# A change to a kernel

A Trainium2 kernel in raw Bass. Each change is traced through the code before it is run; then its result is given, and at the end why.

## The inputs

From the reference program:

~~~python
kernel_name = 'mk_flamingo_gated_d2_seqx_r8_3b70f5'
~~~

The reference program's inputs, by name, type and shape:

~~~text
x: float32 [32, 128, 128]
ctx_1024: float32 [32, 128, 128]
g_xattn: float32 [2]
g_ffn: float32 [2]
L0_xattn_ifgate_w: float32 [16, 384]
L0_xattn_ifgate_b: float32 [16]
L0_xattn_outnorm_w: float32 [128]
L0_ffn_W1: float32 [512, 128]
L0_ffn_b1: float32 [512]
L0_ffn_W2: float32 [128, 512]
L0_ffn_b2: float32 [128]
L1_ffn_gate_weight: float32 [8, 128]
L1_ffn_w1: float32 [8, 512, 128]
L1_ffn_b1: float32 [8, 512]
L1_ffn_w2: float32 [8, 128, 512]
L1_ffn_b2: float32 [8, 128]
~~~

## The kernel

This version passes the check below. Parts that the changes do not touch are left out, as marked.

~~~python
import math
from contextlib import ExitStack
import concourse.bass as bass
import concourse.mybir as mybir
F32 = mybir.dt.float32
BF16 = mybir.dt.bfloat16
I16 = mybir.dt.int16
I32 = mybir.dt.int32
U32 = mybir.dt.uint32
ALU = mybir.AluOpType
ACT = mybir.ActivationFunctionType
AX = mybir.AxisListType.X
P = 128
B = 32
D = 128
NH, DH = 8, 16
HID = 512
NC = HID // P
E = 8
G4 = B // 4
TOK = B * P
KTH = 4 * 128 * 6
MAGIC = 12582912.0
BIG = 1e30
LN_EPS, NORM_EPS, BACKEND_EPS = 1e-5, 1e-6, 5e-5
GATE_CAP = 15.0
VW = DH + 1
HALF = P // 2
QC = P // 2
LAG = 4
EACH = 2
NSTEP = HALF + LAG
RTW = QC + 1
GROUPS = (NSTEP - LAG + EACH - 1) // EACH
PAIRS = NSTEP // 2
MOVE = 4
MOVES = HALF // MOVE
JB = 7
TURNS = (QC + JB - 1) // JB
RADIX = 3.8
LN_R = math.log(RADIX)
UP_W, DIAG_W, MEET_W = 1.079, 0.5395, 1.5
SLACK = 0.41
LOG_A = 2.0 / (2.0 ** 23 * math.log2(RADIX))
LOG_B = 2.0 * (HALF - 0.5 + (0.043 - 127.0) / math.log2(RADIX))
XCUTS = [(512, 1024), (1024, 2048), (2048, 3072), (3072, 4096)]
SHIFT = [31] + [29 - 2 * n for n in range(15)] + [0]
ROUNDS = len(SHIFT)
NS = 2
def program(nc, x, ctx_, g_x, g_f, if_w, if_b, on_w, a_w1, a_b1, a_w2, a_b2, gate_w, m_w1, m_b1, m_w2, m_b2, out):
    with ExitStack() as stack:
        def sb(name, shape, dt=F32):
            return stack.enter_context(nc.sbuf_tensor(name, shape, dt))
        def sem(name):
            return stack.enter_context(nc.semaphore(name))
# ... lines 56 to 59 left out
        A = sb("A", [P, 16384])
# ... lines 61 to 63 left out
        PS = stack.enter_context(nc.psum_tensor("PS", [P, 8, 512], F32))
        xn = xn_w1[:].rearrange("p (b d) -> p b d", b=B)
        kT = kT_w2
        qTm = A[:, 0:8192].rearrange("p (r c) -> p r c", r=2)
        bmask = A[:, 8192:9216].bitcast(BF16).rearrange("p (k h t) -> p k h t", k=4, h=4)
# ... lines 69 to 71 left out
        av_part = A[:, 15360:16384].bitcast(BF16).rearrange("p (w g t) -> p w g t", w=2, g=G4)
# ... lines 73 to 76 left out
        decay = [t.rearrange("p (s c) -> p s c", s=2) for t in (Bm[:, 8704:9728], A[:, 13312:14336])]
        smat = A[:, 10240:12288].rearrange("p (n s c) -> p n s c", n=2, s=2)
        mblk = Bm[:, 10752:12800].bitcast(BF16).rearrange("p (g h t) -> p g h t", g=G4, h=4)
# ... lines 80 to 116 left out
        identb = sb("identb", [P, P], BF16)
# ... lines 118 to 124 left out
        selb = slab2[:, 0:256].bitcast(BF16).rearrange("p (k t) -> p k t", k=4)
# ... lines 126 to 137 left out
        tgr = sb("tgr", [P, 4])
        tg = sb("tg", [P, 4])
# ... lines 140 to 146 left out
        sums = Bm[:, 6656:7680].rearrange("p (n t) -> p n t", n=2)
# ... lines 148 to 185 left out
        S = {n: sem(n) for n in (
# ... lines 187 to 206 left out
        def bank(n, a=0, b=512):
            return PS[:, n, a:b]
        def bankb(n):
            return PS[:, n, 0:256].bitcast(BF16)
        bias_bank_b = PS[:, 6, :].bitcast(BF16)
        def g4(ap, g):
            return ap[:, 4 * g:4 * g + 4]
        def four(ap):
            return ap.rearrange("p (k t) -> p k t", k=4)
        def rep(ap, n):
            return ap.unsqueeze(1).to_broadcast([ap.shape[0], n, ap.shape[1]])
        def kept(m):
            return oall[:, 4 * (m % 4):4 * (m % 4) + 4, :].rearrange("p b (s w) -> p (b s) w", s=2)
        def heads(m):
            return kept(m).rearrange("p n (j w) -> p n j w", j=4)
        def by_head(ap):
            return ap.rearrange("p (n j w) -> p n j w", j=4, w=DH)
        def spread_out(f):
            return f.rearrange("p (n j) -> p n j", j=4).unsqueeze(3).to_broadcast([P, 8, 4, DH])
        def last(ap, n):
            return ap.unsqueeze(2).to_broadcast([ap.shape[0], ap.shape[1], n])
        def raw_load(sp, n):
            if n >= 4:
                sp.wait_ge(S["raw_turned"], n - 3)
            if n < E:
                dst, src = four(wraw[:, n % 4, :]), m_w1[n].rearrange("(c p) d -> p c d", c=NC)
            else:
                dst, src = wraw[:, n % 4, :], m_w2[n - E]
            sp.dma_start(dst, src).then_inc(raw_in[n % 4], 16)
        def weights(n):
            return (w1h, w1l) if n < E else (w2h, w2l)
# ... lines 238 to 271 left out
        def _(pool):
            steps = [0]
            def link(ins):
                steps[0] += 1
                ins.then_inc(S["pool_step"], 1)
                pool.wait_ge(S["pool_step"], steps[0])
            pool.memset(identf[:], 0.0)
            pool.memset(identb[:], 0.0)
            pool.memset(tri[:], 1.0)
            pool.memset(neg[:], 0.0)
            pool.memset(ones[:], 1.0)
            pool.iota(pidx[:, 0:1], [[0, 1]], base=0, channel_multiplier=1)
            pool.iota(hidx[:], [[1, 8]], base=0, channel_multiplier=0)
            pool.iota(iota2[:], [[2, P]], base=0, channel_multiplier=0, allow_small_or_imprecise_dtypes=True)
            link(pool.memset(b2blk[:], 0.0))
            line = [[1, P]]
            pool.affine_select(out=identf[:], in_=identf[:], compare_op=ALU.not_equal, fill=1.0, base=0, pattern=line, channel_multiplier=-1)
            pool.affine_select(out=identb[:], in_=identb[:], compare_op=ALU.not_equal, fill=1.0, base=0, pattern=line, channel_multiplier=-1)
            pool.affine_select(out=tri[:], in_=tri[:], compare_op=ALU.is_ge, fill=0.0, base=0, pattern=line, channel_multiplier=-1)
            pool.affine_select(out=neg[:], in_=neg[:], compare_op=ALU.is_ge, fill=-BIG, base=0, pattern=line, channel_multiplier=-1).then_inc(S["consts_made"], 1)
# ... lines 292 to 296 left out
            pool.wait_ge(S["consts_made"], 1)
            pool.tensor_scalar(identn[:], identb[:], -1.0, 0.0, ALU.mult, ALU.add)
            pool.memset(vaug[:, :, :, DH:VW], 1.0)
            for c in range(4):
# ... lines 301 to 304 left out
            def chain(ins, m, i):
                ins.then_inc(S["onto_step"], 1)
                pool.wait_ge(S["onto_step"], m * 6 + i)
            def normed(m):
                pool.wait_ge(S["roots_ready"], m + 1)
                f = lambda k: fin[:, k, 32 * m:32 * m + 32]
                t = osq[:, m % 2]
                chain(pool.tensor_tensor(f(2), f(0), f(0), ALU.mult), m, 1)
                chain(pool.tensor_tensor(f(2), f(2), f(1), ALU.mult), m, 2)
                chain(pool.tensor_scalar(f(2), f(2), -0.5, 1.5, ALU.mult, ALU.add), m, 3)
                chain(pool.tensor_tensor(f(0), f(0), f(2), ALU.mult), m, 4)
                chain(pool.tensor_tensor(by_head(t), heads(m)[:, :, :, 0:DH], spread_out(f(0)), ALU.mult), m, 5)
                chain(pool.tensor_tensor(four(t), four(t), rep(onw_b[:], 4), ALU.mult), m, 6)
            def onto(m):
                pool.tensor_tensor(g4(xs, m), g4(xs, m), four(osq[:, m % 2]), ALU.add).then_inc(S["x2_ready"], 1)
# ... lines 320 to 337 left out
            pool.wait_ge(S["xq_ready"], 4)
            pool.tensor_tensor(xs[:], xs[:], rep(ab2_b[:], B), ALU.add).then_inc(S["b2_added"], 1)
            pool.wait_ge(S["hq_ready"], G4)
            link(pool.memset(idw, 0.0))
# ... lines 342 to 354 left out
            def low(blk, e, c):
                pool.wait_ge(S["h_gelu"], blk * (E * NC) + (e * NC + c + 5))
                pool.tensor_tensor(hl[:, e % 2, c, :], hf[:, e % 2, c, :], hh[:, e % 2, c, :], ALU.subtract).then_inc(S["h_low_pool"], 1)
            with pool.Fori(0, NS) as blk:
                for e in range(E):
                    for c in range(NC):
                        low(blk, e, c)
            b2f = b2blk[:].rearrange("p k d -> p (k d)")
            pool.wait_ge(S["b2_in"], 16 * 12)
            link(pool.tensor_copy(b2parts, b2f))
            pool.tensor_tensor(b2parts[64:96], b2f[64:96], b2parts[64:96], ALU.subtract).then_inc(S["b2_split"], 1)
        @block.scalar
        def _(act):
            steps = [0]
            def link(ins):
                steps[0] += 1
                ins.then_inc(S["act_step"], 1)
                act.wait_ge(S["act_step"], steps[0])
            def ln(n, halves=(0, 1)):
                for h in halves:
                    act.wait_ge(S["bn_done"], 2 * n + h + 1)
                    if n == 1 and h == 0:
                        w = slice(16 * h, 16 * h + 16)
                        link(act.activation(lnt[:, 5, w], lnt[:, 4, w], ACT.Ln, bias=cst[:, 0:1]))
                        act.activation(lnt[:, 7, w], lnt[:, 5, w], ACT.Exp, scale=-0.5).then_inc(S["ln_sqrt"], 1)
                        continue
                    act.activation(lnt[:, 5, 16 * h:16 * h + 16], lnt[:, 4, 16 * h:16 * h + 16], ACT.Sqrt, bias=cst[:, 0:1]).then_inc(S["ln_sqrt"], 1)
            act.sem_inc(S["h_gelu"], 4)
            act.wait_ge(S["tg_in_ready"], 1)
            act.activation(tg[:], tgr[:], ACT.Tanh).then_inc(S["tg_ready"], 1)
            def keep_ctx(g):
                act.wait_ge(S["c_turned"], g + 1)
                act.activation(kT[:, 512 * g:512 * g + 512], bank(2 + g % 2), ACT.Copy).then_inc(S["k_kept"], 1)
            def keep_queries(g):
                act.wait_ge(S["q_turned"], g + 1)
                for r in range(2):
                    ins = act.activation(qTm[:, r, 512 * g:512 * g + 512], bank(g % 2), ACT.Copy, scale=pm[:, r:r + 1])
                ins.then_inc(S["q_kept"], 1)
            def keep_sums(n):
                act.wait_ge(S["gates_summed"], n + 1)
                act.activation(sums[:, n], bank(4 + n), ACT.Copy).then_inc(S["gates_kept"], 1)
            act.wait_ge(S["power_ready"], 1)
            for g in range(2):
                keep_ctx(g)
            ln(0, (0,))
            for g in range(2, 6):
                keep_ctx(g)
            for g in range(4):
                keep_queries(g)
            for g in range(6, G4):
                keep_ctx(g)
            ln(0, (1,))
            keep_sums(0)
            for g in range(4, G4):
                keep_queries(g)
            keep_sums(1)
            act.wait_ge(S["gates_biased"], 1)
            act.activation(pre, pre, ACT.Tanh, scale=1.0 / GATE_CAP).then_inc(S["gates_capped"], 1)
            act.wait_ge(S["gates_capped"], 1)
            link(act.activation(nlf, pre[:, :, NH:2 * NH], ACT.Exp, scale=-GATE_CAP))
            act.activation(nlf, nlf, ACT.Ln, bias=cst[:, 3:4]).then_inc(S["nlf_ready"], 1)
            act.wait_ge(S["gates_turned"], 2)
            for b in range(B // 2):
                ins = act.activation(square[:, b], cs[:, b, :], ACT.Square, accum_out=aa[:, b:b + 1])
            ins.then_inc(S["csq_done"], 1)
            fl = lambda v, w: v[:, w].rearrange("p g t -> p (g t)")
            for r in range(2):
                for w in range(2):
                    if r == 0:
                        act.wait_ge(S["m_ready" if w else "av_ready"], G4 if w else 2)
                    else:
                        act.wait_ge(S["left_over"], w + 1)
                    act.activation(fl(av_cut, w), fl(av_res if r else av, w), ACT.Copy).then_inc(S["cut_done"], 1)
            act.wait_ge(S["left_over"], 3)
            act.activation(fl(av_part, 0), fl(av_res, 0), ACT.Identity, scale=pm[:, 4:5]).then_inc(S["part_ready"], 1)
            act.preload_act_table_set("natural_log_exp_and_others")
            act.wait_ge(S["m_tok_ready"], 1)
            act.activation(expnm[:], expnm[:], ACT.Exp).then_inc(S["expnm_ready"], 1)
            act.wait_ge(S["scale_ready"], 1)
            act.activation(wtmp[:, 0:HID], w1n, ACT.Identity, scale=qs[:, 2:3], bias=cst[:, 2:3])
            act.activation(wtmp[:, HID:2 * HID], w2n, ACT.Identity, scale=qs[:, 3:4], bias=cst[:, 2:3]).then_inc(S["w_scaled"], 1)
            def weights_exp(b, half):
                act.wait_ge(S["ld_ready"], 2 * b + half + 1)
                if b >= 2:
                    act.wait_ge(S["prod_done"], 2 * b + half - 3)
                act.activation(decay[b % 2][:, half, :], bank(half), ACT.Exp).then_inc(S["exp_done"], 1)
            def keep_turned(b):
                act.wait_ge(S["av_done"], 2 * b + 2)
                if b >= 2:
                    act.wait_ge(S["o_turned"], b - 1)
                act.activation(ot[:, b % 2].rearrange("p m t -> p (m t)"), bank(6, 0, 2 * P), ACT.Copy).then_inc(S["ot_kept"], 1)
            def keep(b):
                act.wait_ge(S["o_turned"], b + 1)
                if b % 4 == 0 and b >= 16:
                    act.wait_ge(S["x2_ready"], b // 4 - 3)
                own = bank(7, 0, 2 * P).rearrange("p (j w) -> p j w", j=NH)[:, :, 0:VW]
                act.activation(oall[:, b % 16, :].rearrange("p (j w) -> p j w", j=NH), own, ACT.Copy).then_inc(S["o_kept"], 1)
            def squares(m):
                if m >= 2:
                    act.wait_ge(S["x2_ready"], m - 1)
                act.wait_ge(S["o_kept"], 4 * m + 4)
                act.activation(by_head(osq[:, m % 2]), heads(m)[:, :, :, 0:DH], ACT.Square).then_inc(S["osq_done"], 1)
            def roots(m):
                act.wait_ge(S["osum_done"], m + 1)
                f = lambda k: fin[:, k, 32 * m:32 * m + 32]
                if m == G4 - 1:
                    act.activation(f(0), f(1), ACT.Sqrt).then_inc(S["roots_ready"], 1)
                    return
                act.activation(f(2), f(1), ACT.Ln).then_inc(S["root_step"], 1)
                act.wait_ge(S["root_step"], m + 1)
                act.activation(f(0), f(2), ACT.Exp, scale=-0.5).then_inc(S["roots_ready"], 1)
            for b in range(B):
                weights_exp(b, 0)
                weights_exp(b, 1)
                if b == 5:
                    act.wait_ge(S["power_ready"], 1)
                    act.activation(pwf[:], iota2[:], ACT.Exp, scale=0.5 * LN_R, bias=cst[:, 4:5]).then_inc(S["powers_made"], 1)
                    act.activation(pwh[:], iota2[:, 0:QC], ACT.Exp, scale=0.5 * LN_R, bias=pm[:, 10:11]).then_inc(S["powers_made"], 1)
                if b % 4 == 3 and b >= 7:
                    roots(b // 4 - 1)
# ... lines 475 to 499 left out
            def scale_x(c):
                if c >= 2:
                    act.wait_ge(S["ln_done"], G4 + 2 * c - 2)
                w = slice(*XCUTS[c])
                act.activation(xqi[:, w], xn_w1[:, w], ACT.Copy, scale=qs[:, 8:9]).then_inc(S["x_scaled"], 1)
# ... lines 505 to 507 left out
            for nb in range(G4):
# ... lines 509 to 516 left out
                act.wait_ge(S["k_less"], nb + 1)
                act.activation(kT[:, 512 * nb:512 * nb + 512], bank(6), ACT.Identity, bias=identf[:, 0:1]).then_inc(S["k_moved"], 1)
            act.preload_act_table_set("sqrt_and_others")
            act.wait_ge(S["scale_ready"], 3)
            for nb in range(G4):
# ... lines 522 to 524 left out
            def norm_column(g):
                act.wait_ge(S["ln_done"], 2 * G4 - 4 + g + 1)
                act.activation(xn[:, 4 * g:4 * g + 4, 0], lnt[:, 6, 4 * g:4 * g + 4], ACT.Copy).then_inc(S["x3_normed"], 1)
            def keep_x3(g):
                act.wait_ge(S["x3T_turned"], g + 1)
                if g >= 2:
                    act.wait_ge(S["dsum_done"], g - 1)
                act.activation(xT2[:, g % 2, :], bank(g % 2), ACT.Copy, scale=-2.0).then_inc(S["x3T_kept"], 1)
            def clip_distances(g):
                act.wait_ge(S["csq_done"], 2)
                act.wait_ge(S["dsum_done"], g + 1)
                for k in range(4):
                    ins = act.activation(dsq[:, 4 * g + k, :], bank(2 + g % 2, P * k, P * k + P), ACT.Relu, bias=aa[:, 4 * g + k:4 * g + k + 1])
                ins.then_inc(S["dsq_act"], 1)
# ... lines 539 to 553 left out
            def pass_edges(e):
                s0, s1 = EACH * e, min(EACH * e + EACH, NSTEP - LAG)
                act.wait_ge(S["row_done"], s1)
                act.activation(rt[HALF:P, s0 + LAG + 1:s1 + LAG + 1, 0], rt[0:HALF, s0 + 1:s1 + 1, QC], ACT.Copy).then_inc(S["edge_kept"], 1)
            def move_codes(m):
                s0 = LAG + MOVE * m
                act.wait_ge(S["code_step"], 2 * (s0 + MOVE))
                act.activation(kb[0:HALF, MOVE * m:MOVE * m + MOVE, QC:P], kb[HALF:P, s0:s0 + MOVE, 0:QC], ACT.Copy).then_inc(S["w_moved"], 1)
# ... lines 562 to 566 left out
            act.wait_ge(S["meet_turned"], 1)
            act.activation(zt[:, 0:HALF], PS[0:HALF, 0, 0:HALF], ACT.Copy).then_inc(S["meet_kept"], 1)
            move_codes(MOVES - 2)
            act.wait_ge(S["meet_turned"], 2)
            act.activation(zt[:, HALF:P], PS[0:HALF, 1, 0:HALF], ACT.Copy).then_inc(S["meet_kept"], 1)
            move_codes(MOVES - 1)
            act.wait_ge(S["crossed"], 1)
            act.activation(ee[B:2 * B, HALF:HALF + 1], crossing[:, 3:4], ACT.Copy, scale=MEET_W).then_inc(S["enter_ready"], 1)
            def high(n):
                act.wait_ge(S["raw_turned"], n + 1)
                act.activation(weights(n)[0][:, n % E], four(bank(4 + n % 4)), ACT.Copy).then_inc(S["raw_kept"], 1)
            def rest(n):
                act.wait_ge(S["w_left"], n + 1)
                act.activation(weights(n)[1][:, n % E], four(bank(4 + n % 4)), ACT.Copy).then_inc(S["w_split"], 1)
# ... lines 581 to 600 left out
            def gelu(blk, e):
                act.wait_ge(S["y_ready"], blk * E + (e + 1))
                for c in range(NC):
                    act.wait_ge(S["h_ready"], blk * (E * NC) + (e * NC + c + 1))
                    b1 = small_t[:, 48 + e * NC + c:49 + e * NC + c]
                    act.activation(hf[:, e % 2, c, :], bank(c), ACT.Gelu_apprx_tanh, bias=b1).then_inc(S["h_gelu"], 1)
            def keep_y(blk, e):
                act.wait_ge(S["y_ready"], blk * E + (e + 3))
                act.activation(ykept[:, bass.ds(blk * (512 * E) + e * 512, 512)], bank(4 + e % 2), ACT.Copy).then_inc(S["y_added"], 1)
# ... lines 610 to 629 left out
        def _(dve):
            steps = [0]
            def link(ins):
                steps[0] += 1
                ins.then_inc(S["dve_step"], 1)
                dve.wait_ge(S["dve_step"], steps[0])
            def ts(out, a, s1, s2, op0, op1=ALU.bypass):
                return dve.tensor_scalar(out, a, s1, s2, op0, op1)
            def ln_stats(n, h):
                w = slice(16 * h, 16 * h + 16)
                t = lambda k: lnt[:, k, w]
                dve.tensor_tensor(t(0), bns[:, w, 1], bns[:, w, 4], ALU.add)
                dve.tensor_tensor(t(1), bns[:, w, 1], bns[:, w, 4], ALU.subtract)
                link(dve.tensor_tensor(t(2), bns[:, w, 2], bns[:, w, 5], ALU.add))
                ts(t(3), t(0), 0.5, None, ALU.mult)
                link(dve.tensor_tensor(t(6), t(1), t(1), ALU.mult))
                link(ts(t(6), t(6), 0.25, None, ALU.mult))
                dve.scalar_tensor_tensor(out=t(4), in0=t(2), scalar=1.0 / D, in1=t(6), op0=ALU.mult, op1=ALU.add).then_inc(S["bn_done"], 1)
            def ln_scales(n, h):
                w = slice(16 * h, 16 * h + 16)
                dve.wait_ge(S["ln_sqrt"], 2 * n + h + 1)
                if n == 1 and h == 0:
                    t, y = lnt[:, 1, w], lnt[:, 7, w]
                    link(dve.tensor_tensor(t, y, y, ALU.mult))
                    link(dve.scalar_tensor_tensor(out=t, in0=lnt[:, 4, w], scalar=LN_EPS, in1=t, op0=ALU.add, op1=ALU.mult))
                    link(ts(t, t, -0.5, 1.5, ALU.mult, ALU.add))
                    link(dve.tensor_tensor(y, y, t, ALU.mult))
                else:
                    link(dve.reciprocal(lnt[:, 7, w], lnt[:, 5, w]))
            def ln_apply(h, src, dst, groups=range(4)):
                for b in range(16 * h + 4 * groups[0], 16 * h + 4 * groups[-1] + 4):
                    ins = ts(dst[:, b, :], src[:, b, :], lnt[:, 3, b:b + 1], lnt[:, 7, b:b + 1], ALU.subtract, ALU.mult)
                    if b % 4 == 3:
                        ins.then_inc(S["ln_done"], 1)
            def norms(h):
                w = slice(16 * h, 16 * h + 16)
                link(dve.tensor_tensor(lnt[:, 6, w], lnt[:, 4, w], lnt[:, 7, w], ALU.mult))
                dve.scalar_tensor_tensor(out=lnt[:, 6, w], in0=lnt[:, 6, w], scalar=-0.5 * D, in1=lnt[:, 7, w], op0=ALU.mult, op1=ALU.mult)
            def ln(n, src, dst, src_ready=None):
                for h in range(2):
                    for b in range(16 * h, 16 * h + 16):
                        if src_ready is not None:
                            src_ready(b)
                        ins = dve.bn_stats(bns[:, b, :], src[:, b, :])
                    link(ins)
                    ln_stats(n, h)
                for h in range(2):
                    ln_scales(n, h)
                    ln_apply(h, src, dst)
            def spread(n):
                dve.wait_ge(S["mm_turned"], n + 1)
                link(dve.tensor_reduce(gq[0:2, 0:1], PS[0:2, 7, 0:P], AX, ALU.max))
                ts(gq[0:2, 2:4], identf[0:2, 0:2], gq[0:2, 0:1], None, ALU.mult).then_inc(S["mm_global"], 1)
                dve.wait_ge(S["mm_spread"], n + 1)
                link(dve.tensor_copy(mm[:, 2:4], bank(7, P, P + 2)))
            def affine(o):
                q = lambda k: qs[:, o + k:o + k + 1]
                link(dve.tensor_tensor(q(0), mm[:, 2:3], mm[:, 3:4], ALU.add))
                link(ts(q(1), q(0), 1.0 / 255.0, 1e-8, ALU.mult, ALU.max))
                link(dve.reciprocal(q(0), q(1)))
                link(ts(q(2), q(0), mm[:, 3:4], MAGIC, ALU.mult, ALU.add))
                link(ts(q(2), q(2), MAGIC, -128.0, ALU.subtract, ALU.add))
                link(ts(q(2), q(2), -128.0, 127.0, ALU.max, ALU.min))
                ts(q(3), q(2), -1.0, 127.0, ALU.mult, ALU.add)
                link(ts(q(2), q(2), -1.0, -128.0, ALU.mult, ALU.add))
# ... lines 695 to 719 left out
            for k in range(4):
                ts(selb[:, k, :], ones[:], pm[:, 6 + k:7 + k], None, ALU.mult)
                ins = ts(bmask[:, k], last(hpos[:, 0:4], P), pm[:, 6 + k:7 + k], None, ALU.mult)
            link(ins)
            dve.memset(gw, 0.0)
            def x_here(b):
                if b % 8 == 0:
                    dve.wait_ge(x_in[b // 8], 16)
            for h in range(2):
# ... lines 729 to 733 left out
                if h == 0:
# ... lines 735 to 737 left out
                    dve.tensor_tensor(gw[:, 1, 0:16], small_t[:, 16:32], small_t[:, 32:48], ALU.add).then_inc(S["small_kept"], 1)
                    dve.tensor_copy(tgr[:, 0:1], tgr[:, 0:1]).then_inc(S["tg_in_ready"], 1)
                ln_scales(0, h)
                ln_apply(h, xs, xn)
# ... lines 742 to 744 left out
            dve.tensor_reduce(mm[:, 0:2], Bm[:, 12800:13824].rearrange("p (w c) -> p w c", w=2), AX, ALU.max,
                              apply_absolute_value=True).then_inc(S["mm_ready"], 1)
            for c in range(2, 4):
                dve.wait_ge(ctx_in[c], 16)
# ... lines 749 to 781 left out
            def left_over(w, r, src):
                dve.wait_ge(S["cut_done"], 2 * r + w + 1)
                dve.scalar_tensor_tensor(out=fl(av_res, w), in0=fl(av_cut, w), scalar=pm[:, 2 + r:3 + r], in1=fl(src, w),
                                         op0=ALU.mult, op1=ALU.add).then_inc(S["left_over"], 1)
            left_over(0, 0, av)
            dve.wait_ge(S["m_ready"], G4)
            left_over(1, 0, av)
            for j in range(2):
                dve.wait_ge(S["m_turned"], j + 1)
                mtok = bank(2 + j).rearrange("p (g s k r h) -> p g s k r h", g=4, s=2, k=4, r=4)
                by_half = lambda v, s: v[:, 16 * j:16 * j + 16, 4 * s:4 * s + 4].rearrange("p (g k) h -> p g k h", g=4)
                for half in range(2):
                    ins = dve.tensor_tensor(by_half(expnm, half), by_half(ncs, half), mtok[:, :, half, :, 0, :], ALU.subtract)
            ins.then_inc(S["m_tok_ready"], 1)
            left_over(0, 1, av_res)
            left_over(1, 1, av_res)
            dve.wait_ge(S["left_over"], 4)
            link(ts(fl(av_part, 1), fl(av_res, 1), pm[:, 4:5], None, ALU.mult))
            for h in range(4):
                ins = ts(mblk[:, :, h, :], av_part[:, 1], hneg[:, h:h + 1], None, ALU.mult)
            ins.then_inc(S["mblk_ready"], 1)
            def weights_of(b, half):
                dve.wait_ge(S["exp_done"], 2 * b + half + 1)
                dve.wait_ge(S["sc_ready"], 2 * b + half + 1)
                if b >= 2:
                    dve.wait_ge(S["av_done"], 2 * b + half - 3)
                dve.tensor_tensor(smat[:, b % 2, half, :].rearrange("p (j c) -> p j c", j=2),
                                  decay[b % 2][:, half, :].rearrange("p (j c) -> p j c", j=2),
                                  PS[:, 2 + 2 * half:4 + 2 * half, 0:256], ALU.mult).then_inc(S["prod_done"], 1)
            def divisors(m):
                f = lambda k: fin[:, k, 32 * m:32 * m + 32]
                dve.wait_ge(S["o_kept"], 4 * m + 4)
                s3 = heads(m)[:, :, :, DH]
                chain(dve.scalar_tensor_tensor(out=f(0).rearrange("p (n j) -> p n j", j=4), in0=s3, scalar=-1.0, in1=s3, op0=ALU.mult, op1=ALU.max), m, 1)
                chain(dve.scalar_tensor_tensor(out=f(0), in0=f(0), scalar=4 * BACKEND_EPS,
                                              in1=expnm[:].rearrange("p b h -> p (b h)")[:, 32 * m:32 * m + 32],
                                              op0=ALU.add, op1=ALU.max), m, 2)
                dve.scalar_tensor_tensor(out=f(2), in0=f(0), scalar=NORM_EPS, in1=f(0), op0=ALU.mult, op1=ALU.mult)
            def mean_squares(m):
                f = lambda k: fin[:, k, 32 * m:32 * m + 32]
                dve.wait_ge(S["osq_done"], m + 1)
                chain(dve.tensor_reduce(f(1), osq[:, m % 2].rearrange("p (m w) -> p m w", w=DH), AX, ALU.add), m, 3)
                dve.scalar_tensor_tensor(out=f(1), in0=f(1), scalar=1.0 / DH, in1=f(2), op0=ALU.mult, op1=ALU.add).then_inc(S["osum_done"], 1)
            def x_stats(m):
                dve.wait_ge(S["x2_ready"], m + 1)
                for b in range(4 * m, 4 * m + 4):
                    ins = dve.bn_stats(bns[:, b, :], xs[:, b, :])
                return ins
            def x_range(m, w):
                op = ALU.max if w == 0 else ALU.min
                return dve.tensor_reduce(hmm[:, w, 4 * m:4 * m + 4], g4(xs, m), AX, op)
            def chain(ins, m, i):
                ins.then_inc(S["norm_step"], 1)
                dve.wait_ge(S["norm_step"], m * 3 + i)
            dve.wait_ge(S["tg_ready"], 1)
            ts(onw_b[:], onw_b[:], 1.0, tg[:, 0:1], ALU.add, ALU.mult)
            dve.tensor_tensor(ab2_b[:], ab2_b[:], tg[:, 2:3].to_broadcast([P, D]), ALU.mult)
            dve.wait_ge(S["expnm_ready"], 1)
            ts(expnm[:], expnm[:], 4.0, 4 * BACKEND_EPS, ALU.mult, ALU.add).then_inc(S["gain_ready"], 1)
# ... lines 841 to 868 left out
            def late_norm(m):
                t = osq[:, (m + 1) % 2]
                f = fin[:, 0, 32 * m:32 * m + 32]
                dve.wait_ge(S["roots_ready"], m + 1)
                link(dve.reciprocal(f, f))
                dve.wait_ge(S["weighted"], 1)
                link(dve.tensor_tensor(by_head(t), by_head(t), spread_out(f), ALU.mult))
                dve.tensor_tensor(g4(xs, m), g4(xs, m), four(t), ALU.add).then_inc(S["x2_ready"], 1)
# ... lines 877 to 889 left out
            ln_scales(1, 1)
            link(dve.tensor_tensor(hmm[:], hmm[:], rep(lnt[:, 3, :], 2), ALU.subtract))
            link(dve.tensor_tensor(hmm[:], hmm[:], rep(lnt[:, 7, :], 2), ALU.mult))
            link(ts(hmm[:, 1, :], hmm[:, 1, :], -1.0, None, ALU.mult))
            dve.tensor_reduce(mm[:, 0:2], hmm[:], AX, ALU.max).then_inc(S["mm_ready"], 1)
# ... lines 895 to 906 left out
            def cut_x(c):
                w = slice(*XCUTS[c])
                dve.wait_ge(S["x_scaled"], c + 1)
                ts(xq[:, w], xqi[:, w], qs[:, affine_x + 2:affine_x + 3], qs[:, affine_x + 3:affine_x + 4],
                   ALU.max, ALU.min).then_inc(S["xq_ready"], 1)
# ... lines 912 to 932 left out
            def add2(nb):
                dve.wait_ge(S["ffn2_done"], nb + 1)
                dve.scalar_tensor_tensor(out=g4(xs, nb), in0=four(bank(nb % 2)), scalar=qs[:, 13:14], in1=g4(xs, nb),
                                         op0=ALU.mult, op1=ALU.add).then_inc(S["ffn2_added"], 1)
            def x3_stats(g):
                dve.wait_ge(S["ffn2_added"], g + 1)
                for b in range(4 * g, 4 * g + 4):
                    ins = dve.bn_stats(bns[:, b, :], xs[:, b, :])
                return ins
# ... lines 942 to 953 left out
            def square_distances(g):
                dve.wait_ge(S["dsum_done"], g + 1)
                for k in range(4):
                    ins = ts(dsq[:, 4 * g + k, :], bank(2 + g % 2, P * k, P * k + P), aa[:, 4 * g + k:4 * g + k + 1], 0.0, ALU.add, ALU.max)
                ins.then_inc(S["dsq_ready"], 1)
# ... lines 959 to 1014 left out
            def meet(ins, i):
                ins.then_inc(S["meet_step"], 1)
                dve.wait_ge(S["meet_step"], i)
# ... lines 1018 to 1038 left out
            dve.wait_ge(S["e_turned"], 1)
            ts(et, PS[0:HALF, 0, 0:P].bitcast(I32), LOG_A, LOG_B, ALU.mult, ALU.add).then_inc(S["track_logged"], 1)
            dve.wait_ge(S["e_turned"], 2)
            ends = bank(3, 0, 2 * B).rearrange("p (w b) -> p w b", w=2)
# ... lines 1043 to 1047 left out
            def path_of(g):
                dve.wait_ge(S["far_ready"], g + 1)
                for b in range(4 * g, 4 * g + 4):
                    ins = ts(path[:, b, :], pathm[:, b, :], eT[:, 1, b:b + 1], None, ALU.is_le)
                ins.then_inc(S["path_ready"], 1)
            def add_expanded(g):
                dve.wait_ge(S["expanded"], g + 1)
                dve.scalar_tensor_tensor(out=g4(xs, g), in0=four(bank(1 + g % 2)), scalar=tg[:, 1:2], in1=g4(xs, g),
                                         op0=ALU.mult, op1=ALU.add).then_inc(S["expanded_added"], 1)
            def stats(g):
                dve.wait_ge(S["expanded_added"], g + 1)
                for b in range(4 * g, 4 * g + 4):
                    ins = dve.bn_stats(bns[:, b, :], xs[:, b, :])
                return ins
# ... lines 1062 to 1087 left out
            def count(k):
                return dve.tensor_scalar(selw[:, k, :], lgf, cand[:, k:k + 1].bitcast(F32), None, ALU.is_lt, ALU.add, accum_out=sel[:, k:k + 1])
            def round_start(n):
                w = 3 if 0 < n < ROUNDS - 1 else 1
                if n:
                    link(dve.scalar_tensor_tensor(out=cand[:, 0:w], in0=digit[:, 0:w], scalar=SHIFT[n], in1=key.to_broadcast([P, w]),
                                                  op0=ALU.logical_shift_left, op1=ALU.bitwise_xor))
                for k in range(w):
                    ins = count(k)
                ins.then_inc(S["count_ready"], 1)
            def round_end(n):
                dve.wait_ge(S["count_all"], n + 1)
                if n == 0:
                    link(ts(sel[:, 4:5], bank(7, 0, 1), KTH - 1.0, None, ALU.is_gt))
                    link(dve.copy_predicated(key, sel[:, 4:5].bitcast(U32), ones32))
                    return
                w = 1 if n == ROUNDS - 1 else 3
                link(dve.tensor_scalar(sel[:, 8:8 + w], bank(7, 0, w), KTH - 1.0, None, ALU.is_le, ALU.add, accum_out=sel[:, 4:5]))
                link(ts(step, sel[:, 4:5], float(1 << SHIFT[n]), None, ALU.mult))
                link(dve.tensor_tensor(key, key, step, ALU.bitwise_xor))
            def gates():
                link(dve.scalar_tensor_tensor(out=gts, in0=lg, scalar=key.bitcast(F32), in1=lg, op0=ALU.is_ge, op1=ALU.mult))
                ts(gts, gts, tg[:, 3:4], None, ALU.mult).then_inc(S["gates_ready"], 1)
                dve.wait_ge(S["gates_ready"], 1)
                by_group = gts.rearrange("p (g k) e -> p g (k e)", g=G4)
                dve.tensor_copy(gparts[:, :, 0:32], by_group)
                dve.tensor_copy(gparts[:, :, 64:96], by_group).then_inc(S["gh_ready"], 1)
                dve.wait_ge(S["gh_ready"], 1)
                dve.tensor_tensor(gparts[:, :, 32:64], by_group, gparts[:, :, 0:32], ALU.subtract).then_inc(S["gl_ready"], 1)
            def search(n):
                round_end(n)
                round_start(n + 1)
            def low_parts(blk, e):
                for c in range(NC):
                    dve.wait_ge(S["h_gelu"], blk * (E * NC) + (e * NC + c + 5))
                    dve.tensor_tensor(hl[:, e % 2, c, :], hf[:, e % 2, c, :], hh[:, e % 2, c, :], ALU.subtract).then_inc(S["h_low_dve"], 1)
            def gated_sum(blk, e):
                dve.wait_ge(S["y_ready"], blk * E + (e + 3))
                dve.wait_ge(S["y_added"], blk * E + (e + 2))
                for k in range(4):
                    row = xs[:].rearrange("p b d -> p (b d)")[:, bass.ds(blk * 512 + k * P, P)]
                    gate = gts.rearrange("p b e -> p (b e)")[:, bass.ds(blk * (4 * E) + (k * E + e), 1)]
                    ins = dve.scalar_tensor_tensor(out=row, in0=bank(4 + e % 2, P * k, P * k + P), scalar=gate, in1=row,
                                                   op0=ALU.mult, op1=ALU.add)
                ins.then_inc(S["y_added"], 1)
            def late_sum(j, e):
                for k in range(4):
                    if e:
                        dve.wait_ge(S["late_added"], j * (4 * E) + (4 * (e - 1) + k + 1))
                    row = xs[:].rearrange("p b d -> p (b d)")[:, bass.ds(j * 512 + k * P, P)]
                    gate = gts.rearrange("p b e -> p (b e)")[:, bass.ds(j * (4 * E) + (k * E + e), 1)]
                    kept = ykept[:, bass.ds(j * (512 * E) + (e * 512 + k * P), P)]
                    dve.scalar_tensor_tensor(out=row, in0=kept, scalar=gate, in1=row,
                                             op0=ALU.mult, op1=ALU.add).then_inc(S["late_added"], 1)
            def bias_sum(blk):
                rows = slice(512 * blk, 512 * blk + 512) if isinstance(blk, int) else bass.ds(blk * 512, 512)
                row = xs[:].rearrange("p b d -> p (b d)")[:, rows]
                dve.tensor_tensor(row, row, gbias[:, rows], ALU.add).then_inc(S["bias_added"], 1)
            round_start(0)
            for n in range(NS * E):
# ... lines 1148 to 1176 left out
        def _(pe):
            def keep_warm(n, products):
                for _ in range(products):
                    pe.matmul(bank(n), identb[:], rep(neg[:], 4), start=True, stop=True)
            def spread(n):
                pe.wait_ge(S["mm_ready"], n + 1)
                pe.transpose(PS[0:2, 7, 0:P], mm[:, 0:2], identf[:]).then_inc(S["mm_turned"], 1)
                pe.wait_ge(S["mm_global"], n + 1)
                pe.matmul(bank(7, P, P + 2), ones[0:2, :], gq[0:2, 2:4], start=True, stop=True).then_inc(S["mm_spread"], 1)
            pe.sem_inc(S["y_ready"], 2)
            pe.wait_ge(S["consts_made"], 1)
# ... lines 1188 to 1193 left out
            def turn_ctx(g):
                if g % 2 == 0:
                    pe.wait_ge(ctx_in[g // 2], 16)
                if g >= 2:
                    pe.wait_ge(S["k_kept"], g - 1)
                for k in range(4):
                    ins = pe.transpose(bank(2 + g % 2, P * k, P * k + P), cs[:, 4 * g + k, :], identf[:])
                ins.then_inc(S["c_turned"], 1)
            def turn_x(g):
                pe.wait_ge(S["ln_done"], g + 1)
                if g >= 2:
                    pe.wait_ge(S["q_kept"], g - 1)
                for k in range(4):
                    ins = pe.transpose(bank(g % 2, P * k, P * k + P), xn[:, 4 * g + k, :], identf[:])
                ins.then_inc(S["q_turned"], 1)
            def ctx_sums(n):
                pe.wait_ge(S["small_kept"], 1)
                pe.wait_ge(S["k_kept"], 4 * n + 4)
                for s in range(4):
                    g = 4 * n + s
                    pe.matmul(PS[32 * s:32 * s + 32, 4 + n, :], gw[:, 1], kT[:, 512 * g:512 * g + 512],
                              start=True, stop=False, skip_group_check=True)
            def query_sums(n):
                pe.wait_ge(S["q_kept"], 4 * n + 4)
                for r in range(2):
                    for s in range(4):
                        g = 4 * n + s
                        ins = pe.matmul(PS[32 * s:32 * s + 32, 4 + n, :], gw[:, 0], qTm[:, r, 512 * g:512 * g + 512],
                                        start=False, stop=(r == 1), skip_group_check=True)
                ins.then_inc(S["gates_summed"], 1)
            def turn_sums(n):
                pe.wait_ge(S["gates_kept"], n + 1)
                for k in range(4):
                    ins = pe.transpose(bank(2 + n, P * k, P * k + P), sums[:, n, P * k:P * k + P], identf[:])
                ins.then_inc(S["gates_turned"], 1)
# ... lines 1229 to 1245 left out
            spread(0)
            pe.wait_ge(S["nlf_ready"], 1)
            pe.matmul(bank(5, 0, B * NH), tri[:], nlf.rearrange("p b h -> p (b h)"), start=True, stop=True).then_inc(S["cumsum_done"], 1)
            pe.wait_ge(S["a_ready"], 1)
            for j in range(2):
                for g in range(4):
                    ins = pe.transpose(bank(j, P * g, P * g + P), A[:, 12288 + P * (4 * j + g):12288 + P * (4 * j + g + 1)], identf[:])
                ins.then_inc(S["a_turned"], 1)
            for j in range(2):
                pe.wait_ge(S["m_ready"], 4 * (j + 1))
                for g in range(4):
                    ins = pe.transpose(bank(2 + j, P * g, P * g + P), av[:, 1, 4 * j + g, :], identf[:])
                ins.then_inc(S["m_turned"], 1)
            pe.wait_ge(S["scale_ready"], 1)
            keep_warm(7, 16)
            pe.wait_ge(S["m_tok_ready"], 1)
            pe.wait_ge(S["mblk_ready"], 1)
            pe.wait_ge(S["part_ready"], 1)
            pe.wait_ge(S["vaug_ready"], 4)
            pe.wait_ge(S["q_kept"], G4)
            pe.wait_ge(S["out_cleared"], 1)
            pe.wait_ge(S["mask_swapped"], 2)
            def exponents(b):
                g, k = b // 4, b % 4
                if b >= 1:
                    pe.wait_ge(S["exp_done"], 2 * b)
                tiles = [(half, c, slice(64 * half, 64 * half + 64), slice(64 * c, 64 * c + 64)) for half in range(2) for c in range(2)]
                for half, c, rows, keys in tiles:
                    pe.matmul(PS[keys, half, :], selb[rows, k, keys], mblk[rows, g].rearrange("p h t -> p (h t)"), start=True, stop=False)
                for half, c, rows, keys in tiles:
                    pe.matmul(PS[keys, half, :], av_part[rows, 0, g, keys], bmask[rows, k].rearrange("p h t -> p (h t)"), start=False, stop=False)
                for half, c, rows, keys in tiles:
                    mask = neg if c == half else negs
                    ins = pe.matmul(PS[keys, half, :], identb[rows, rows], rep(mask[rows], 4), start=False, stop=True)
                    if c:
                        ins.then_inc(S["ld_ready"], 1)
            def scores(b):
                for r in range(4):
                    if b >= 1 and r % 2 == 0:
                        pe.wait_ge(S["prod_done"], 2 * b - 1 + r // 2)
                    rows = slice(32 * r, 32 * r + 32)
                    ins = pe.matmul(PS[:, 2 + r, 0:256], kT[rows, P * b:P * b + P], qTm[rows, :, P * b:P * b + P], start=True, stop=True)
                    if r % 2:
                        ins.then_inc(S["sc_ready"], 1)
            def weigh(b):
                if b >= 1:
                    pe.wait_ge(S["ot_kept"], b)
                for half in range(2):
                    pe.wait_ge(S["prod_done"], 2 * b + half + 1)
                    for j in range(4):
                        ins = pe.matmul(PS[32 * j:32 * j + VW, 6, P * half:P * half + P], vaug[:, b, 4 * half + j, :],
                                        smat[:, b % 2, half, P * j:P * j + P], start=True, stop=True)
                    ins.then_inc(S["av_done"], 1)
            def turn(b):
                pe.wait_ge(S["ot_kept"], b + 1)
                if b >= 1:
                    pe.wait_ge(S["o_kept"], b)
                for half in range(2):
                    ins = pe.transpose(bank(7, P * half, P * half + P), ot[:, b % 2, half, :], identf[:])
                ins.then_inc(S["o_turned"], 1)
            for b in range(B):
                exponents(b)
                scores(b)
                if b >= 1:
                    weigh(b - 1)
                if b >= 2:
# ... lines 1312 to 1317 left out
            for n in range(2):
                for c in range(NC):
                    w = slice(HID * n + P * c, HID * n + P * c + P)
                    ins = pe.transpose(bankb(5 + n)[:, P * c:P * c + P], wqb[:, w], identb[:])
                ins.then_inc(S["wq_turned"], 1)
            spread(1)
            for nb in range(G4):
# ... lines 1325 to 1330 left out
                for k in range(4):
                    b = 4 * nb + k
                    ins = pe.transpose(bankb(nb % 2)[:, P * k:P * k + P], xq[:, P * b:P * b + P], identb[:])
                ins.then_inc(S["xq_turned"], 1)
                pe.wait_ge(S["xqT_kept"], nb + 1)
                pe.wait_ge(S["wq_kept"], 2)
                for c in range(NC):
                    if nb >= 1:
                        pe.wait_ge(S["gelu_done"], NC * (nb - 1) + c + 1)
                    pe.matmul(bank(2 + c), w1q[:, P * c:P * c + P], xqT[:, 512 * nb:512 * nb + 512], start=True, stop=True).then_inc(S["ffn1_done"], 1)
                if nb == 0:
                    pe.wait_ge(S["less_made"], 1)
                else:
                    pe.wait_ge(S["k_moved"], nb)
                pe.matmul(bank(6), less, kT[:, 512 * nb:512 * nb + 512], start=True, stop=True).then_inc(S["k_less"], 1)
            spread(2)
            for nb in range(G4):
# ... lines 1348 to 1355 left out
            def turn_x3(g):
                if g < 2:
                    pe.wait_ge(S["ffn2_added"], G4 - 1 + g)
                pe.wait_ge(S["x3_normed"], g + 1)
                if g >= 2:
                    pe.wait_ge(S["x3T_kept"], g - 1)
                for k in range(4):
                    ins = pe.transpose(bank(g % 2, P * k, P * k + P), xn[:, 4 * g + k, :], identf[:])
                ins.then_inc(S["x3T_turned"], 1)
            def clipped(g):
                if g in (2, 5):
                    pe.wait_ge(S["dsq_act"], 1 + g // 5)
                else:
                    pe.wait_ge(S["dsq_ready"], g + 1 - (g > 2) - (g > 5))
            def squared_distances(g):
                pe.wait_ge(S["x3T_kept"], g + 1)
                pe.wait_ge(S["k_moved"], g + 1)
                if g >= 2:
                    clipped(g - 2)
                for k in range(4):
                    b = 4 * g + k
                    ins = pe.matmul(bank(2 + g % 2, P * k, P * k + P), kT[:, P * b:P * b + P], xT2[:, g % 2, P * k:P * k + P],
                                    start=True, stop=True)
                ins.then_inc(S["dsum_done"], 1)
            turn_x3(0)
# ... lines 1381 to 1387 left out
            for n in range(TURNS):
                if n >= 4:
                    pe.wait_ge(S["dist_kept"], n - 3)
                for j in range(JB * n, min(JB * n + JB, QC)):
                    o = NSTEP * (j - JB * n)
                    for q in range(2):
                        for c in range(2):
                            rows, col = slice(HALF * c, HALF * c + HALF), P - 1 - QC * q - j if c else QC * q + j
                            ins = pe.matmul(PS[64 * q + 32 * c:64 * q + 32 * c + 32, 4 + n % 4, o:o + NSTEP], dsq[rows, :, col],
                                            idw[rows, (1 - q) * LAG:(1 - q) * LAG + NSTEP], start=True, stop=True)
                ins.then_inc(S["d_turned"], 1)
            pe.wait_ge(S["dist_kept"], TURNS)
            for q in range(2):
                rows = slice(HALF * q, HALF * q + HALF)
                pe.wait_ge(S["row_done"], HALF + LAG * q)
                pe.transpose(PS[0:HALF, q, 0:HALF], rt[rows, HALF + LAG * q, 1:RTW], identf[rows, rows]).then_inc(S["meet_turned"], 1)
            for q in range(2):
                pe.wait_ge(S["meet_kept"], q + 1)
# ... lines 1406 to 1408 left out
            def turn_weights(n):
                pe.wait_ge(raw_in[n % 4], 16 * (n // 4 + 1))
                if n >= 4:
                    pe.wait_ge(S["w_split"], n - 3)
                for c in range(NC):
                    ins = pe.matmul(bank(4 + n % 4, P * c, P * c + P), wraw[:, n % 4, P * c:P * c + P], identf[:],
                                    start=(c == 0), stop=False, skip_group_check=True)
                ins.then_inc(S["raw_turned"], 1)
            def take_high(n):
                pe.wait_ge(S["raw_kept"], n + 1)
                pe.matmul(bank(4 + n % 4), identn[:], weights(n)[0][:, n % E].rearrange("p c t -> p (c t)"),
                          start=False, stop=True, skip_group_check=True).then_inc(S["w_left"], 1)
            for n in range(2 * E + 1):
                if n < 2 * E:
# ... lines 1423 to 1426 left out
            pe.transpose(PS[0:HALF, 0, 0:HALF], ee[:, 1:HALF + 1], identf[0:2 * B, 0:2 * B])
            pe.transpose(PS[0:HALF, 0, HALF:P], ee[:, 0:HALF], identf[0:2 * B, 0:2 * B]).then_inc(S["e_turned"], 1)
            pe.wait_ge(S["track_logged"], 1)
            logs = et.rearrange("p (w c b) -> p w c b", w=2, c=2)
            pe.matmul(PS[0:HALF, 3, 0:2 * B], identf[HALF:P, HALF:P], logs[:, :, 0], start=True, stop=True)
            pe.matmul(PS[HALF:P, 3, 0:2 * B], flip, logs[:, :, 1], start=True, stop=True).then_inc(S["e_turned"], 1)
            for g in range(G4):
                pe.wait_ge(S["path_ready"], g + 1)
# ... lines 1435 to 1456 left out
            def hidden(blk, e):
                xw = slice(512 * blk, 512 * blk + 512) if isinstance(blk, int) else bass.ds(blk * 512, 512)
                for c in range(NC):
                    pe.wait_ge(S["h_gelu"], blk * (E * NC) + (e * NC + c + 1))
                    pe.matmul(bank(c), w1h[:, e, c, :], x4h[:, xw], start=True, stop=False)
                    pe.matmul(bank(c), w1h[:, e, c, :], x4l[:, xw], start=False, stop=False)
                    pe.matmul(bank(c), w1l[:, e, c, :], x4h[:, xw], start=False, stop=True).then_inc(S["h_ready"], 1)
                    if isinstance(blk, int) and blk * E + e < ROUNDS and c == (1 if blk or e else 2):
                        counts(blk * E + e)
# ... lines 1466 to 1479 left out
            def counts(n):
                w = 1 if n in (0, ROUNDS - 1) else 3
                pe.wait_ge(S["count_ready"], n + 1)
                pe.matmul(bank(7, 0, w), ones[:], sel[:, 0:w], start=True, stop=True).then_inc(S["count_all"], 1)
            def turn_gates():
                pe.wait_ge(S["gl_ready"], 1)
                for g in range(G4):
                    ins = pe.transpose(bias_bank_b[0:96, P * g:P * g + P], gparts[:, g, :], identb[:])
                ins.then_inc(S["gt_turned"], 1)
            def gated_bias(g):
                if g == 0:
                    pe.wait_ge(S["gt_kept"], 1)
                    pe.wait_ge(S["b2_split"], 1)
                if g >= 2:
                    pe.wait_ge(S["gb_kept"], g - 1)
                pe.matmul(bank(6 + g % 2), gpT[:, P * g:P * g + P], b2parts, start=True, stop=True).then_inc(S["gb_done"], 1)
            hidden(0, 0)
            for blk in range(NS):
# ... lines 1498 to 1522 left out
_INS = ['x', 'ctx_1024', 'g_xattn', 'g_ffn', 'L0_xattn_ifgate_w', 'L0_xattn_ifgate_b', 'L0_xattn_outnorm_w', 'L0_ffn_W1',
        'L0_ffn_b1', 'L0_ffn_W2', 'L0_ffn_b2', 'L1_ffn_gate_weight', 'L1_ffn_w1', 'L1_ffn_b1', 'L1_ffn_w2', 'L1_ffn_b2']
_OUTS = [((32, 128, 128), 'float32')]
def kernel(**inputs):
# ... lines 1527 to 1532 left out
    for name in _INS:
        a = _np.ascontiguousarray(inputs[name])
        arrays[f"in_{name}_dram"] = a
        args.append(nc.dram_tensor(f"in_{name}_dram", a.shape, _mybir.dt.from_np(a.dtype), kind="ExternalInput").ap())
    for i, (shape, dtype) in enumerate(_OUTS):
        dt = _mybir.dt.from_np(_np.dtype(dtype))
        args.append(nc.dram_tensor(f"out_{i}_dram", shape, dt, kind="ExternalOutput").ap())
# ... lines 1540 to 1544 left out
~~~

## The check

Each version is built for the chip and then run in the instruction-level simulator with its race detector on. The run must end, and the outputs must be finite and agree with the reference within bounds. A version can fail by a data race, a semaphore race, a deadlock, NaN or inf, wrong values, a read of memory that it has not written, or a refusal by the build. The simulator fills memory that was never written with NaN and refuses most reads of bytes that still belong to an earlier tile.

## Change 1, to the kernel above

~~~diff
--- before.py
+++ after.py
@@ -437,7 +437,7 @@
                 act.wait_ge(S["ld_ready"], 2 * b + half + 1)
                 if b >= 2:
                     act.wait_ge(S["prod_done"], 2 * b + half - 3)
-                act.activation(decay[b % 2][:, half, :], bank(half), ACT.Exp).then_inc(S["exp_done"], 1)
+                act.activation(decay[b % 2][:, half, :], bank(half + 4 * (b % 2)), ACT.Exp).then_inc(S["exp_done"], 1)
             def keep_turned(b):
                 act.wait_ge(S["av_done"], 2 * b + 2)
                 if b >= 2:
@@ -807,7 +807,7 @@
                     dve.wait_ge(S["av_done"], 2 * b + half - 3)
                 dve.tensor_tensor(smat[:, b % 2, half, :].rearrange("p (j c) -> p j c", j=2),
                                   decay[b % 2][:, half, :].rearrange("p (j c) -> p j c", j=2),
-                                  PS[:, 2 + 2 * half:4 + 2 * half, 0:256], ALU.mult).then_inc(S["prod_done"], 1)
+                                  bank(2 + half).rearrange("p (j c) -> p j c", j=2), ALU.mult).then_inc(S["prod_done"], 1)
             def divisors(m):
                 f = lambda k: fin[:, k, 32 * m:32 * m + 32]
                 dve.wait_ge(S["o_kept"], 4 * m + 4)
@@ -1267,16 +1267,17 @@
             pe.wait_ge(S["mask_swapped"], 2)
             def exponents(b):
                 g, k = b // 4, b % 4
-                if b >= 1:
-                    pe.wait_ge(S["exp_done"], 2 * b)
+                if b >= 2:
+                    pe.wait_ge(S["exp_done"], 2 * b - 2)
+                at = 4 * (b % 2)
                 tiles = [(half, c, slice(64 * half, 64 * half + 64), slice(64 * c, 64 * c + 64)) for half in range(2) for c in range(2)]
                 for half, c, rows, keys in tiles:
-                    pe.matmul(PS[keys, half, :], selb[rows, k, keys], mblk[rows, g].rearrange("p h t -> p (h t)"), start=True, stop=False)
+                    pe.matmul(PS[keys, at + half, :], selb[rows, k, keys], mblk[rows, g].rearrange("p h t -> p (h t)"), start=True, stop=False)
                 for half, c, rows, keys in tiles:
-                    pe.matmul(PS[keys, half, :], av_part[rows, 0, g, keys], bmask[rows, k].rearrange("p h t -> p (h t)"), start=False, stop=False)
+                    pe.matmul(PS[keys, at + half, :], av_part[rows, 0, g, keys], bmask[rows, k].rearrange("p h t -> p (h t)"), start=False, stop=False)
                 for half, c, rows, keys in tiles:
                     mask = neg if c == half else negs
-                    ins = pe.matmul(PS[keys, half, :], identb[rows, rows], rep(mask[rows], 4), start=False, stop=True)
+                    ins = pe.matmul(PS[keys, at + half, :], identb[rows, rows], rep(mask[rows], 4), start=False, stop=True)
                     if c:
                         ins.then_inc(S["ld_ready"], 1)
             def scores(b):
@@ -1284,7 +1285,7 @@
                     if b >= 1 and r % 2 == 0:
                         pe.wait_ge(S["prod_done"], 2 * b - 1 + r // 2)
                     rows = slice(32 * r, 32 * r + 32)
-                    ins = pe.matmul(PS[:, 2 + r, 0:256], kT[rows, P * b:P * b + P], qTm[rows, :, P * b:P * b + P], start=True, stop=True)
+                    ins = pe.matmul(bank(2 + r // 2, 256 * (r % 2), 256 * (r % 2) + 256), kT[rows, P * b:P * b + P], qTm[rows, :, P * b:P * b + P], start=True, stop=True)
                     if r % 2:
                         ins.then_inc(S["sc_ready"], 1)
             def weigh(b):
~~~

### Trace

1. The hunks in order.
- `weights_exp` (ScalarE) reads `bank(half + 4 * (b % 2))` in place of `bank(half)`: banks 0, 1 for even b and 4, 5 for odd b.
- `weights_of` (VectorE) reads `bank(2 + half)` split as `(j c)`, j=2, c=256, in place of `PS[:, 2 + 2 * half:4 + 2 * half, 0:256]`.
- `exponents` (TensorE) waits `exp_done >= 2 * b - 2` for b >= 2, and writes banks `at + half`, with `at = 4 * (b % 2)`.
- `scores` (TensorE) writes `bank(2 + r // 2, 256 * (r % 2), 256 * (r % 2) + 256)` in place of `PS[:, 2 + r, 0:256]`.

2. Does `weights_exp` read the bank that `exponents` wrote for the same b? For b=0, `at`=0, giving banks 0, 1; ScalarE reads 0 and 1. For b=1, `at`=4, giving 4, 5; ScalarE reads `half + 4`. For b=17 it is 4, 5 again, and for b=31 likewise. `ld_ready` rises at c == 1 in the third tile loop, so the tiles (0,0), (0,1), (1,0), (1,1) give one increment per half, in half order. The wait is `2 * b + half + 1`: 1, 2 for b=0 and 63, 64 for b=31. PE matmuls complete in program order, so an increment on the c=1 tile also covers the c=0 tile of that half. The pairing holds.

3. Is the relaxed `exp_done` wait enough for reuse of a bank? Each b gives two increments, so b-2 is finished at 2(b-2)+2 = 2b-2. For b=2 the wait is 2 (b=0 both halves, banks 0, 1); for b=3 it is 4 (b=1, banks 4, 5); for b=31 it is 60. The increments come from the one in-order ScalarE queue. `pe.wait_ge(S["exp_done"], 2 * b - 2)` closes the question for b >= 2.

4. For b=1 there is no wait at all before banks 4 and 5. Who used them earlier? `ctx_sums` and `query_sums` wrote them, `keep_sums` read them, and the cumsum wrote `bank(5, 0, B * NH)`. Before this change `scores(0)` wrote banks 4 and 5 at r=2 and r=3, also without a wait on their last reader in the loop. The chain in print runs through `gates_turned`, `nlf_ready`, `cumsum_done` and `m_tok_ready`, the last waited on before the loop, and the new first write at `exponents(1)` is later in PE order than the old one. The cumsum's reader is in left-out lines. Since the first access to these banks only moves later on PE, the change takes no ordering away here.

5. Can the new exponent banks clash with anything in the loop? `weigh` writes bank 6, `turn` bank 7, `scores` now only 2 and 3. ScalarE reads 0, 1, 4, 5, 6, 7 and VectorE 2, 3. Lines 1312 to 1317 of the loop are left out and could hold other PE work. In print there is no overlap. After the loop `bankb(5 + n)` transposes write bank 5, whose last loop reader is now the exp of b=31; `weights_of(31, half)` waits for `exp_done` and `weigh(31)` waits for `prod_done`, so a `weigh(31)` issued earlier on PE orders it, provided the tail calls it (left out).

6. The decay buffer: `act.wait_ge(S["prod_done"], 2 * b + half - 3)` for b=2, half=0 is 1, the product (0, 0), which read `decay[0][:, 0]`. It is unchanged, and running the exponents of b+1 ahead does not bypass it.

7. The VectorE read: r = 2 * half + j is placed at bank 2 + half, column 256 * j. `bank(2 + half).rearrange("p (j c) -> p j c", j=2)` gives j at column 256j, so shape [128, 2, 256] matches `decay` and `smat`. One PSUM input and one SBUF input is legal for VectorE. The data go to the right places.

8. Do the `scores` waits still protect the banks? r=0 waits `prod_done >= 2b - 1`, the product (b-1, 0), the reader of bank 2; r=2 waits 2b, the product (b-1, 1), the reader of bank 3. For b=1 these are 1 and 2, for b=31 they are 61 and 62. VectorE reads bank 2 only after `sc_ready` 2b+1, set at r=1, and PE then writes bank 3. TensorE against VectorE is ordered.

9. Each `scores` matmul has `start=True`, which clears the `has_written` bits of the whole bank. r=1 clears those of r=0, but r=0 is a single matmul with nothing accumulating after it, and only bits are cleared, not data. No wrong sum arises from this.

10. Are the two writes into one bank ordered against each other? `rows = slice(32 * r, 32 * r + 32)`: r=0 uses SBUF partitions 0 to 31 for `kT` and `qTm`, r=1 uses 32 to 63. K is 32, so these sit in row groups 0 and 1, two different row tiles. Both write all 128 partitions: r=0 to bank 2, columns 0 to 255; r=1 to bank 2, columns 256 to 511. For r=2 and r=3 the same happens in bank 3. Between r=0 and r=1 the condition `r % 2 == 0` issues no wait.

11. Does PE order close that? The Trainium skill's PSUM page states that different row tiles may not access one bank at the same time, that software must synchronise them, and that two such writes of one tiling mode into one bank × quadrant raise `PSUM_COLLISION`. The Trainium skill's TensorE page states that row tiles run concurrently with starts about 4 ns apart; the in-order completion it gives does not keep 256-column streams apart. Queue order therefore does not serialize them. The old `PS[:, 2 + r, 0:256]` gave each of the four row tiles its own bank.

12. Is the same pattern in `exponents`? There row half 0 writes bank `at` and row half 1 writes bank `at + 1`; two tiles in one bank differ only in `keys`, that is in column tile and quadrants. That is allowed. The `dsq` matmuls with two row halves in one bank write separate quadrants, 64q + 32c. So only `scores` puts two row tiles into one bank × quadrant.

13. Weighing. Banks, semaphores and layout of the exponent double buffer hold up. The fault is in `scores`, from b=0 on: r=0 and r=1 write all four quadrants of bank 2 from different row tiles with nothing between them, and it recurs for every b in banks 2 and 3. No deadlock or misplaced value is found ahead of it. The forecast is a PSUM bank conflict, reported as a data race, at the first `scores(0)`. What remains for a pass is that the detector might not model row-tile concurrency.

Verdict before the run: it fails with a data race (chance of passing: 14 in 100).

### Result

The version failed with a data race.

~~~text
PsumBankConflict: PSUM bank conflict (core 0): PE WRITE(PS) and the earlier PE WRITE(PS) both use PSUM bank 2, partitions 0-31, and nothing orders them: the earlier instruction is PE instruction #150 and engine PE is only synchronized with PE instructions through #121. PSUM collision: two Tensor Engine matmuls from different row tiles (stationary operands at SBUF partitions 0 and 32, tiling mode 32x128) write the same PSUM bank quadrant (partitions 0-127 and 0-127) without ordering. The PE array runs different row tiles of one tiling mode concurrently; on trn2 this is NRT error 1004 (PSUM_COLLISION) at 4 or more fp32 columns per matmul and silently wrong sums at 1-2 columns.
Prior Instruction I-5725 :  PE Matmult out=[dt.float32@PS_set+1024:[[4096, 128], [1, 256]]] in=[dt.float32@A_set:[[16384, 32], [4096, 2], [1, 128]], dt.float32@kT_w2_set:[[4096, 32], [1, 128]]] start_tensor_calc=True stop_tensor_calc=True tile_size=(32, 128) tile_position=(0, 0) 
Current Instruction I-5726 :  PE Matmult out=[dt.float32@PS_set+1280:[[4096, 128], [1, 256]]] in=[dt.float32@A_set+524288:[[16384, 32], [4096, 2], [1, 128]], dt.float32@kT_w2_set+131072:[[4096, 32], [1, 128]]] start_tensor_calc=True stop_tensor_calc=True tile_size=(32, 128) tile_position=(32, 0)  update:S[sc_ready]++1
~~~

## Trying a fix

Steps 10 and 11 found this: I-5725 and I-5726 are `scores(0)` at r=0 and r=1, tile positions (0, 0) and (32, 0), both in bank 2. A repair must order each pair by completion; no PSUM bank is free, so a separate semaphore does it, leaving `sc_ready` counts alone.

~~~diff
--- before.py
+++ after.py
@@ -63,4 +63,5 @@
         slab2 = sb("slab2", [P, 512])
         PS = stack.enter_context(nc.psum_tensor("PS", [P, 8, 512], F32))
+        score_step = sem("score_step")
         xn = xn_w1[:].rearrange("p (b d) -> p b d", b=B)
         kT = kT_w2
@@ -1286,7 +1287,11 @@
                         pe.wait_ge(S["prod_done"], 2 * b - 1 + r // 2)
                     rows = slice(32 * r, 32 * r + 32)
+                    if r % 2:
+                        pe.wait_ge(score_step, 2 * b + r // 2 + 1)
                     ins = pe.matmul(bank(2 + r // 2, 256 * (r % 2), 256 * (r % 2) + 256), kT[rows, P * b:P * b + P], qTm[rows, :, P * b:P * b + P], start=True, stop=True)
                     if r % 2:
                         ins.then_inc(S["sc_ready"], 1)
+                    else:
+                        ins.then_inc(score_step, 1)
             def weigh(b):
                 if b >= 1:
~~~

Even r raises `score_step` to 2b + r // 2 + 1 on completion, and the following odd r waits for exactly that, ending at 64. Reuse by the next b is ordered through `sc_ready` and `prod_done`. The wait needs only an increment issued before it, so no deadlock arises. Remaining risks are the total of semaphores, since the name list is left out, and a conflict in banks 4 or 5 hidden behind the first fault. Chance of passing: 86 in 100.

The patched version passed the check.

The pass confirms that ordering each pair of row tiles cures the fault; `exponents` in banks 4 and 5 hid no second one, and the semaphore total fits (the patched version was not run on a chip). Both aims stay: double-buffered exponents and packed scores. Given up is the overlap of r=0 with r=1 and of r=2 with r=3; r=1 and r=2 may still overlap, in banks 2 and 3.

## Why change 1 failed

The rule is on the Trainium skill's PSUM page: different row tiles of one tiling mode may not write one bank × quadrant at the same time, disjoint columns included, and software has to order them. Before the change `PS[:, 2 + r, 0:256]` protected these lines by giving each row tile its own bank. A chip would be harmed too: the page measured error 1004 at four or more fp32 columns, and these matmuls have 256.

The trace in hindsight. Steps 10 and 11 decided it, and both hold.

Recounted: the `exp_done` waits 2, 4 and 60 for b=2, 3 and 31; the `prod_done` waits 1, 2 and 61, 62 for b=1 and 31; `ld_ready` 63, 64 at b=31. The "only" of step 12 holds for the printed matmuls. Steps 4 and 5 leaned on left-out lines for the cumsum's reader, the loop's other work and the tail's `weigh(31)`.

The failure settles the doubt of step 13: the checker does model row tiles. The pass of the patched version bears out steps 2 to 7, with the exponents in banks 0, 1, 4 and 5 and the scores packed into banks 2 and 3.

To carry over. When a change packs matmul outputs into fewer PSUM banks, list the stationary operand's start partition for each write: different row tiles of one tiling mode with no wait for the earlier one's completion and no explicit drain between them need different banks or quadrants, even where their columns are disjoint.
